# A change to a kernel

A Trainium2 kernel in raw Bass. Each change is traced through the code before it is run; then its result is given, and at the end why.

## The inputs

From the reference program:

~~~python
kernel_name = 'mk_decoder_postln_d1_seqx_r8_56c187'
~~~

The reference program's inputs, by name, type and shape:

~~~text
x: float32 [16, 128, 128]
ctx_1024: float32 [16, 128, 128]
L0_attn_W_Q: float32 [16, 64, 128]
L0_attn_b_Q: float32 [16, 64]
L0_attn_W_K: float32 [16, 64, 128]
L0_attn_b_K: float32 [16, 64]
L0_attn_W_V: float32 [16, 64, 128]
L0_attn_b_V: float32 [16, 64]
L0_attn_W_O: float32 [16, 128, 64]
L0_attn_b_O: float32 [128]
L0_xattn_Wq: float32 [1024, 128]
L0_xattn_bq: float32 [1024]
L0_xattn_Wk: float32 [1024, 128]
L0_xattn_bk: float32 [1024]
L0_xattn_Wv: float32 [1024, 128]
L0_xattn_bv: float32 [1024]
L0_xattn_Wo: float32 [128, 1024]
L0_xattn_bo: float32 [128]
L0_ffn_routing_token: float32 [128]
L0_ffn_light_gamma: float32 [128]
L0_ffn_light_w1: float32 [128, 64]
L0_ffn_light_b1: float32 [64]
L0_ffn_light_w2: float32 [64, 128]
L0_ffn_light_b2: float32 [128]
L0_ffn_heavy_gamma: float32 [128]
L0_ffn_heavy_w1: float32 [128, 512]
L0_ffn_heavy_b1: float32 [512]
L0_ffn_heavy_w2: float32 [512, 128]
L0_ffn_heavy_b2: float32 [128]
~~~

## The kernel

This version passes the check below. Parts that the changes do not touch are left out, as marked.

~~~python
from contextlib import ExitStack
import concourse.bass as bass
from concourse import mybir
B, T, D = 16, 128, 128
H, DH = 16, 64
HD = H * DH
NC = HD // 128
HALF = T // 2
IH, J, K = 2, 4, 8
FH, FL = 512, 64
NF = FH // 128 + 1
GB = 4
BANK = 512
EPS = 1e-5
NG = B // GB
def build(nc, x_nat, x_t, ctx_t, w_qk, w_v, w_o, b_qk, b_v, b_o,
          w2_q, w2_k, w2_v, w2_o, b2_q, b2_k, b2_v, b2_o,
          w_up, g_light, g_heavy, w_down, w_down_light, b_up, bd_light, bd_heavy,
          ident_in, perm_in, mask_in, out):
    fp32 = mybir.dt.float32
    fp32r = mybir.dt.float32r
    ALU = mybir.AluOpType
    ACT = mybir.ActivationFunctionType
    AX = mybir.AxisListType
    ctx = ExitStack()
    with ctx:
        def sb(name, shape, dtype=fp32):
            return ctx.enter_context(nc.sbuf_tensor(name, shape, dtype))
        def sem(name):
            return ctx.enter_context(nc.semaphore(name))
# ... lines 31 to 64 left out
        row_sum = sb("row_sum", [T, H])
        row_inv = sb("row_inv", [T, H])
# ... lines 67 to 80 left out
        s2 = sb("s2", [128, IH * K * H])
# ... lines 82 to 84 left out
        pb = sb("pb", [128, IH * J * 2 * K * H])
        ot2 = sb("ot2", [128, K * H * 8])
        t2 = sb("t2", [T, D])
        st2 = sb("st2", [T, 6])
# ... lines 89 to 104 left out
        rs3 = sb("rs3", [T, GB])
        wqk, wv, wk2, wv2 = pb, pt, ot2, v2
        ps = ctx.enter_context(nc.psum_tensor("ps", [128, 8 * BANK], fp32))
        def bank(n, cols=BANK, banks=1):
            return ps[:, n * BANK:n * BANK + (banks - 1) * BANK + cols]
        T_BANK = [7, 0, 1, 6]
        V_BANK = [7, 0]
        PV_BANK = [1, 6]
        S_BANK = [7, 0, 1, 6]
        V2, O, PT2, X1T, PV2, Q2, O2, S2 = [2, 3], 4, 5, 2, [3, 4], [5, 2], 3, 4
        BLOCK_BANKS = {"A": [4, 5, 2, 3], "B": [2, 3, 4, 5], "C": [2, 3, 4, 5], "D": [2, 3, 4, 5],
                       "E": [2, 3, 4, 5], "F": [2, 3, 4, 5]}
        def dve_count(group, blk, r):
            return 8 * group + 2 * "ABCD".index(blk) + r + 1
        def k2_dve_count(group, blk, r):
            return 4 * group + 2 * "EF".index(blk) + r + 1
        def k2_act_count(group, blk, r):
            return 4 * group + 2 * "EF".index(blk) + r - 1
        def k2_half(c, h2, pp, kt2, src):
            return (kt2[64 * pp:64 * pp + 64, :].rearrange("p (b g t) -> p b g t", b=GB, g=H)[:, :, 2 * c + h2, :],
                    src.rearrange("p (b e t) -> p b e t", b=GB, e=2)[64 * h2:64 * h2 + 64, :, pp, :])
        def act_count(group, blk, r):
            return 8 * group + 2 * "ABCD".index(blk) + r - 1
        H_BANK, X2T_BANK, Y_BANK = [0, 1], 6, 7
        in_xres = [sem(f"in_xres{i}") for i in range(2)]
        in_xg, in_cg = sem("in_xg"), sem("in_cg")
        in_wqk = [sem(f"in_wqk{i}") for i in range(4)]
        in_bqk = sem("in_bqk")
        in_wv = sem("in_wv")
        in_ident = sem("in_ident")
        in_bv = sem("in_bv")
        in_wo = sem("in_wo")
        in_bo = sem("in_bo")
        in_perm = sem("in_perm")
# ... lines 139 to 150 left out
        mm_qk, mm_v, mm_s, mm_t, mm_pv, mm_o = (sem(n) for n in ("mm_qk", "mm_v", "mm_s", "mm_t", "mm_pv", "mm_o"))
        mm_x1t, mm_k2, mm_q2, mm_v2, mm_s2 = (sem(n) for n in ("mm_x1t", "mm_k2", "mm_q2", "mm_v2", "mm_s2"))
        mm_pt2, mm_pv2, mm_o2, mm_x2t = (sem(n) for n in ("mm_pt2", "mm_pv2", "mm_o2", "mm_x2t"))
        mm_h, mm_y = sem("mm_h"), sem("mm_y")
        qk_by_dve, qk_by_act = sem("qk_by_dve"), sem("qk_by_act")
        v_ready, max_ready, exp_ready = (sem(n) for n in ("v_ready", "max_ready", "exp_ready"))
        inv_ready, p_ready, pt_ready, ot_ready = (sem(n) for n in ("inv_ready", "p_ready", "pt_ready", "ot_ready"))
        xres_ready, sum1_ready, stats1_ready, mv1_ready = (sem(n) for n in ("xres_ready", "sum1_ready", "stats1_ready", "mv1_ready"))
        ve1_ready, rs1_ready, x1_ready, x1b_ready, x1t_ready = (sem(n) for n in ("ve1_ready", "rs1_ready", "x1_ready", "x1b_ready", "x1t_ready"))
        k2_by_dve, k2_by_act = sem("k2_by_dve"), sem("k2_by_act")
        q2_ready, v2s_ready, s2_ready = (sem(n) for n in ("q2_ready", "v2s_ready", "s2_ready"))
        mx2_ready, sub2_ready, exp2_ready, sum2_ready, inv2_ready, p2_ready = (
            sem(n) for n in ("mx2_ready", "sub2_ready", "exp2_ready", "sum2_ready", "inv2_ready", "p2_ready"))
        pb_ready, ot2_ready = sem("pb_ready"), sem("ot2_ready")
        sum2x_ready, stats2_ready, mv2_ready, ve2_ready, rs2_ready = (
            sem(n) for n in ("sum2x_ready", "stats2_ready", "mv2_ready", "ve2_ready", "rs2_ready"))
        x2_ready, ss_ready, ssm_ready, rn_ready, xn_ready, xnt_ready, x2b_ready = (
            sem(n) for n in ("x2_ready", "ss_ready", "ssm_ready", "rn_ready", "xn_ready", "xnt_ready", "x2b_ready"))
        zeroed, half_set, bq_scaled, wup_scaled, bd_summed = (sem(n) for n in ("zeroed", "half_set", "bq_scaled", "wup_scaled", "bd_summed"))
        ht_ready, y_read, stats3_ready, mv3_ready, ve3_ready, rs3_ready, out_ready = (
            sem(n) for n in ("ht_ready", "y_read", "stats3_ready", "mv3_ready", "ve3_ready", "rs3_ready", "out_ready"))
        block = ctx.enter_context(nc.Block())
        FIRST_LOOPED, LAST_LOOPED, LAST = 3, 14, B + 1
        def run_steps(eng, step):
            for s in range(FIRST_LOOPED):
                step(s, s // 2, s // GB, s % GB, s < B, 1 <= s <= B, s >= 2)
            with eng.Fori(0, (LAST_LOOPED + 1 - FIRST_LOOPED) // GB) as i:
                for n in range(FIRST_LOOPED, FIRST_LOOPED + GB):
                    step(GB * i + n, GB // 2 * i + n // 2, i + n // GB, n % GB, True, True, True)
            for s in range(LAST_LOOPED + 1, LAST):
                step(s, s // 2, s // GB, s % GB, s < B, 1 <= s <= B, s >= 2)
        SPLITS = ([(wqk, wqk_hi, wqk_lo, u, in_wqk[u]) for u in range(4)] + [(wv, wv_hi, wv_lo, u, in_wv) for u in range(2)] +
# ... lines 183 to 185 left out
        def _(sp):
            sp.dma_start(xg[:], x_t[0]).then_inc(in_xg, 16)
            for u in range(4):
                sp.dma_start(wqk[:, u * BANK:(u + 1) * BANK], w_qk[:, u * BANK:(u + 1) * BANK]).then_inc(in_wqk[u], 16)
            sp.dma_start(wv[:, 0:HD], w_v).then_inc(in_wv, 16)
            sp.dma_start(cg[:], ctx_t[0]).then_inc(in_cg, 16)
# ... lines 192 to 195 left out
            sp.dma_start(wo2[:], w2_o).then_inc(in_wo2, 16)
            def step(s, h, g, phase, a, bc, d):
                b_par = 1 - phase % 2
                if phase == 3 and not isinstance(s, int):
# ... lines 200 to 202 left out
                    sp.dma_start(cg[:], ctx_t[bass.ds(g + 1, 1)].rearrange("g p t -> p (g t)")).then_inc(in_cg, 16)
                if a and bc and not (isinstance(s, int) and s == B - 1):
                    sp.wait_ge(sum1_ready, s)
                    sp.dma_start(xres[b_par][:], x_nat[bass.ds(s + 1, 1)].rearrange("b p t -> p (b t)")).then_inc(in_xres[b_par], 16)
                if bc:
                    if d:
                        sp.wait_ge(mm_pv2, 2 * s - 2)
                    else:
                        sp.wait_ge(v2s_ready, 2 * s)
# ... lines 212 to 227 left out
        def _(pool):
# ... lines 229 to 234 left out
            for tile, src in ((bdl_row[:], bd_light.partition_broadcast(128)), (bdh_row[:], bd_heavy.partition_broadcast(128)),
                              (gam[:, 0:1], g_light), (gam[:, 1:2], g_heavy), (wup[:], w_up),
                              (wdn[:], w_down), (wdl[:], w_down_light), (bup[:], b_up)):
                pool.dma_start(tile, src).then_inc(in_ffn, 16)
            pool.wait_ge(in_bo, 16)
            pool.wait_ge(in_ffn, 8 * 16)
# ... lines 241 to 243 left out
            pool.wait_ge(in_bo2, 16)
            s2v = s2[:].rearrange("p (i g) -> p i g", g=H)
            def softmax2(s):
                pool.wait_ge(mx2_ready, s - 1)
                nc.gpsimd.tensor_tensor(s2v, s2v, mx2[:].unsqueeze(2).to_broadcast([128, IH * K, H]),
                                        ALU.subtract).then_inc(sub2_ready, 1)
                pool.wait_ge(inv2_ready, s - 1)
                nc.gpsimd.tensor_tensor(s2v, s2v, inv2[:].unsqueeze(2).to_broadcast([128, IH * K, H]),
                                        ALU.mult).then_inc(p2_ready, 1)
            def rstd2(s):
                pool.wait_ge(mv2_ready, s - 1)
                nc.gpsimd.tensor_tensor(ve2[:], mv2[:, 1:2], eps[:, 0:1], ALU.add).then_inc(ve2_ready, 1)
                pool.wait_ge(ve2_ready, s - 1)
                nc.gpsimd.tensor_tensor(rs2[:], ve2[:], minus_half[:, 0:1], ALU.pow).then_inc(rs2_ready, 1)
            def rms2(s):
                pool.wait_ge(ssm_ready, s - 1)
                nc.gpsimd.tensor_tensor(rn[:], ssm[:], minus_half[:, 0:1], ALU.pow).then_inc(rn_ready, 1)
                nc.gpsimd.tensor_tensor(x2b[:, bass.ds((s - 2) * D, D)], x2[:], bdl_row[:], ALU.add).then_inc(x2b_ready, 1)
            def step(s, h, g, phase, a, bc, d):
# ... lines 263 to 266 left out
                if d:
                    softmax2(s)
                if bc:
                    pool.wait_ge(mv1_ready, s)
                    nc.gpsimd.tensor_tensor(ve1[:], mv1[:, 1:2], eps[:, 0:1], ALU.add).then_inc(ve1_ready, 1)
                    pool.wait_ge(ve1_ready, s)
                    nc.gpsimd.tensor_tensor(rs1[:], ve1[:], minus_half[:, 0:1], ALU.pow).then_inc(rs1_ready, 1)
                    pool.wait_ge(x1_ready, s)
                    nc.gpsimd.tensor_tensor(x1b[b_par][:], x1[:], bo2_row[:], ALU.add).then_inc(x1b_ready, 1)
                for half in range(2):
                    if a:
                        pool.wait_ge(inv_ready, 2 * s + half + 1)
                        ph = p[:, half * 8 * T:(half + 1) * 8 * T].rearrange("q (h k) -> q h k", h=8)
                        nc.gpsimd.tensor_tensor(ph, ph, row_inv[:, 8 * half:8 * half + 8].unsqueeze(2).to_broadcast([T, 8, T]),
                                                ALU.mult).then_inc(p_ready, 1)
                    if d and half == 0:
                        rstd2(s)
                if d:
                    rms2(s)
            run_steps(pool, step)
            for g in range(B // GB):
                if g == 0:
                    softmax2(LAST)
                if g == 2:
                    rstd2(LAST)
                    rms2(LAST)
                pool.wait_ge(mv3_ready, g + 1)
                nc.gpsimd.tensor_tensor(ve3[:], mv3[:].rearrange("p (b m) -> p b m", m=2)[:, :, 1], eps[:], ALU.add).then_inc(ve3_ready, 1)
                pool.wait_ge(ve3_ready, g + 1)
                nc.gpsimd.tensor_tensor(rs3[:], ve3[:], minus_half[:], ALU.pow).then_inc(rs3_ready, 1)
        @block.scalar
        def _(act):
            for tile, src, s_in in ((bqk[:], b_qk, in_bqk), (xres[0][:], x_nat[0], in_xres[0]), (ident[:], ident_in, in_ident),
                                    (bv[:], b_v, in_bv), (perm[:], perm_in, in_perm), (bk2[:], b2_k, in_bqk2),
                                    (bq2[:], b2_q, in_bqk2), (mask[:], mask_in, in_mask), (xres[1][:], x_nat[1], in_xres[1])):
                act.dma_start(tile, src).then_inc(s_in, 16)
            def split_hi(n):
                tile, hi, _, u, loaded = SPLITS[n]
                act.wait_ge(loaded, 16)
                nc.scalar.activation(hi[:, u * BANK:(u + 1) * BANK], tile[:, u * BANK:(u + 1) * BANK], ACT.Copy).then_inc(w_hi, 1)
            def x_high(group):
                act.wait_ge(in_xg, 16 * group + 16)
                nc.scalar.activation(xg_hi[:], xg[:], ACT.Copy).then_inc(x_hi, 1)
            def c_high(group):
                act.wait_ge(in_cg, 16 * group + 16)
                nc.scalar.activation(cg_hi[:], cg[:], ACT.Copy).then_inc(c_hi, 1)
            def qk_out(group, blk):
                for r in (2, 3):
                    u = 4 * "ABCD".index(blk) + r
                    dst = (qt if u < NC else kt)[:, (u % NC) * GB * T:(u % NC + 1) * GB * T]
                    act.wait_ge(mm_qk, 16 * group + u + 1)
                    nc.scalar.activation(dst, bank(BLOCK_BANKS[blk][r]), ACT.Identity, bias=bqk[:, u:u + 1],
                                         scale=DH ** -0.5 if u < NC else 1.0).then_inc(qk_by_act, 1)
            def k2_out(group, blk):
                for r in (2, 3):
                    c = 4 * "EF".index(blk) + r
                    act.wait_ge(mm_k2, 8 * group + c + 1)
                    for h2 in range(2):
                        for pp in range(2):
                            dst, src = k2_half(c, h2, pp, kt2, bank(BLOCK_BANKS[blk][r]))
                            last = nc.scalar.activation(dst, src, ACT.Identity, bias=bk2[64 * h2:64 * h2 + 64, c:c + 1])
                    last.then_inc(k2_by_act, 1)
            def exp2(s):
                act.wait_ge(sub2_ready, s - 1)
                nc.scalar.activation(s2[:], s2[:], ACT.Exp, scale=DH ** -0.5).then_inc(exp2_ready, 1)
            def regrouped(s, ih):
                act.wait_ge(mm_pv2, 2 * (s - 2) + ih + 1)
                nc.scalar.activation(
                    ot2[:].rearrange("p (k h e) -> p k h e", k=K, h=H)[:, :, :, ih * J:(ih + 1) * J].rearrange("p k h j -> p j k h"),
                    bank(PV2[ih]).rearrange("p (j k h) -> p j k h", j=J, k=K), ACT.Copy).then_inc(ot2_ready, 1)
            def normed_x2(s):
                act.wait_ge(rn_ready, s - 1)
                nc.scalar.activation(xn[:], x2[:], ACT.Copy, scale=rn[:, 0:1]).then_inc(xn_ready, 1)
            def x2_transposed(s, where):
                act.wait_ge(mm_x2t, s - 1)
                nc.scalar.activation(xnt[:, bass.ds((s - 2) * T, T)], bank(where, T), ACT.Copy).then_inc(xnt_ready, 1)
            def step(s, h, g, phase, a, bc, d):
                par, b_par = phase % 2, 1 - phase % 2
                def transposed(u):
                    act.wait_ge(mm_t, 4 * s - 4 + u + 1)
                    nc.scalar.activation(pt[:, u * BANK:(u + 1) * BANK], bank(T_BANK[u]), ACT.Copy).then_inc(pt_ready, 1)
                def exponentials(q):
                    act.wait_ge(max_ready, 4 * s + q + 1)
                    for pos in range(4):
                        hd = 8 * (q // 2) + 2 * pos + q % 2
                        last = nc.scalar.activation(p[:, hd * T:(hd + 1) * T], bank(S_BANK[q])[:, pos * T:(pos + 1) * T], ACT.Exp,
                                                    bias=neg_max[:, hd:hd + 1], accum_out=row_sum[:, hd:hd + 1])
                    last.then_inc(exp_ready, 1)
                static = isinstance(s, int)
                if static and s == 0:
                    x_high(0)
                    split_hi(0)
                    split_hi(1)
                    act.wait_ge(bq_scaled, 1)
                    qk_out(0, "A")
                    split_hi(2)
                    qk_out(0, "B")
                    split_hi(3)
                if bc:
                    transposed(0)
                    transposed(1)
                if phase == 0 and a:
                    qk_out(g, "C")
                if static and s == 0:
                    split_hi(4)
                    split_hi(5)
                if bc:
                    transposed(2)
                    transposed(3)
# ... lines 376 to 378 left out
                    qk_out(g, "D")
                if phase == 1 and a:
                    k2_out(g, "F")
                if static and s == 0:
                    c_high(0)
                    split_hi(6)
                    split_hi(7)
                if a:
                    for u in range(2):
                        act.wait_ge(mm_v, 2 * s + u + 1)
                        nc.scalar.activation(v[par][:, u * BANK:(u + 1) * BANK], bank(V_BANK[u]), ACT.Copy).then_inc(v_ready, 1)
                if not static or s > 2:
                    x2_transposed(s - 1, V_BANK[0])
                if a:
                    exponentials(0)
                if phase == 0 and bc and a:
                    act.wait_ge(mm_v2, 2 * s)
                    c_high(g)
                if bc:
                    act.wait_ge(mm_x1t, s)
                    nc.scalar.activation(x1t[:], bank(X1T, T), ACT.Copy).then_inc(x1t_ready, 1)
                if a:
                    exponentials(1)
                if phase == 3 and not static:
                    act.wait_ge(mm_v, 2 * s + 2)
                    x_high(g + 1)
                if a:
                    exponentials(2)
                if d:
                    regrouped(s, 0)
                if a:
                    exponentials(3)
                if d:
                    regrouped(s, 1)
                if phase == 3 and not static:
                    qk_out(g + 1, "A")
                if static and s == 0:
                    split_hi(8)
                    split_hi(9)
                if bc:
                    act.wait_ge(mm_s2, s)
                    sp2 = bank(S2, BANK, 2).rearrange("p (i g j) -> p i g j", g=H, j=J)
                    for j in range(J):
                        last = nc.scalar.activation(s2[32 * j:32 * j + 32, :].rearrange("p (i g) -> p i g", g=H),
                                                    sp2[32 * j:32 * j + 32, :, :, j], ACT.Copy)
                    last.then_inc(s2_ready, 1)
                if d:
                    normed_x2(s)
                if phase == 3 and not static:
                    qk_out(g + 1, "B")
                if phase == 0 and a:
                    if static and s == 0:
                        act.wait_ge(in_bqk2, 32)
                    k2_out(g, "E")
            run_steps(act, step)
            act.wait_ge(in_ffn, 8 * 16)
            for g in range(B // GB):
                if g == 0:
                    exp2(LAST)
                    x2_transposed(LAST - 1, X2T_BANK)
                if g == 1:
                    regrouped(LAST, 0)
                    regrouped(LAST, 1)
                if g == 3:
                    normed_x2(LAST)
                    x2_transposed(LAST, X2T_BANK)
                for c in range(NF):
                    m = 128 if c < NF - 1 else FL
                    act.wait_ge(mm_h, NF * g + c + 1)
                    nc.scalar.activation(ht[c][0:m, :], bank(H_BANK[(NF * g + c) % 2])[0:m, :], ACT.Gelu,
                                         bias=bup[0:m, c:c + 1]).then_inc(ht_ready, 1)
        @block.vector
        def _(dve):
            dve.wait_ge(in_bqk, 16)
            nc.vector.tensor_scalar(bqk[:, 0:NC], bqk[:, 0:NC], DH ** -0.5, None, ALU.mult).then_inc(bq_scaled, 1)
            dve.wait_ge(bq_scaled, 1)
            s2v = s2[:].rearrange("p (i g) -> p i g", g=H)
            def split_lo(n):
                tile, hi, lo, u, _ = SPLITS[n]
                cols = slice(u * BANK, (u + 1) * BANK)
                dve.wait_ge(w_hi, n + 1)
                nc.vector.tensor_tensor(lo[:, cols], tile[:, cols], hi[:, cols].bitcast(fp32), ALU.subtract).then_inc(w_lo, 1)
            def x_low(group):
                dve.wait_ge(x_hi, group + 1)
                nc.vector.tensor_tensor(xg_lo[:], xg[:], xg_hi[:].bitcast(fp32), ALU.subtract).then_inc(x_lo, 1)
            def c_low(group):
                dve.wait_ge(c_hi, group + 1)
                nc.vector.tensor_tensor(cg_lo[:], cg[:], cg_hi[:].bitcast(fp32), ALU.subtract).then_inc(c_lo, 1)
            def qk_out(group, blk):
                for r in (0, 1):
                    u = 4 * "ABCD".index(blk) + r
                    dst = (qt if u < NC else kt)[:, (u % NC) * GB * T:(u % NC + 1) * GB * T]
                    dve.wait_ge(mm_qk, 16 * group + u + 1)
                    nc.vector.tensor_scalar(dst, bank(BLOCK_BANKS[blk][r]), DH ** -0.5 if u < NC else 1.0, bqk[:, u:u + 1],
                                            ALU.mult, ALU.add).then_inc(qk_by_dve, 1)
            def k2_out(group, blk):
                for r in (0, 1):
                    c = 4 * "EF".index(blk) + r
                    dve.wait_ge(mm_k2, 8 * group + c + 1)
                    for h2 in range(2):
                        for pp in range(2):
                            dst, src = k2_half(c, h2, pp, kt2, bank(BLOCK_BANKS[blk][r]))
                            last = nc.vector.tensor_scalar(dst, src, bk2[64 * h2:64 * h2 + 64, c:c + 1], None, ALU.add)
                    last.then_inc(k2_by_dve, 1)
            def max2(s):
                dve.wait_ge(s2_ready, s - 1)
                nc.vector.reduce_max(mx2[:], s2v, AX.X).then_inc(mx2_ready, 1)
            def sums2(s):
                dve.wait_ge(exp2_ready, s - 1)
                nc.vector.reduce_sum(sum2[:], s2v, AX.X).then_inc(sum2_ready, 1)
                dve.wait_ge(sum2_ready, s - 1)
                nc.vector.reciprocal(inv2[:], sum2[:]).then_inc(inv2_ready, 1)
            def block_diagonal(s, ih):
                dve.wait_ge(mm_pt2, s - 1)
                o = pb[:, ih * 1024:(ih + 1) * 1024].rearrange("p (q k h) -> p q k h", q=2 * J, k=K)
                i = bank(PT2)[:, ih * 128:(ih + 1) * 128].rearrange("p (q h) -> p q h", h=H)
                nc.vector.tensor_tensor(o, i.unsqueeze(2).to_broadcast([128, 2 * J, K, H]),
                                        mask[:].unsqueeze(1).unsqueeze(3).to_broadcast([128, 2 * J, K, H]),
                                        ALU.mult).then_inc(pb_ready, 1)
            def stats2(s, par):
                dve.wait_ge(mm_o2, s - 1)
                dve.wait_ge(x1b_ready, s - 1)
                nc.vector.tensor_tensor(t2[:], bank(O2, D), x1b[par][:], ALU.add).then_inc(sum2x_ready, 1)
                dve.wait_ge(sum2x_ready, s - 1)
                nc.vector.bn_stats(st2[:], t2[:]).then_inc(stats2_ready, 1)
                dve.wait_ge(bq_scaled, 1)
                dve.wait_ge(stats2_ready, s - 1)
                nc.vector.bn_aggr(mv2[:], st2[:]).then_inc(mv2_ready, 1)
            def x2_out(s):
                dve.wait_ge(rs2_ready, s - 1)
                nc.vector.tensor_scalar(x2[:], t2[:], mv2[:, 0:1], rs2[:, 0:1], ALU.subtract, ALU.mult).then_inc(x2_ready, 1)
                dve.wait_ge(x2_ready, s - 1)
                nc.vector.tensor_tensor_reduce(out=sq[:], in0=x2[:], in1=x2[:], scale=1.0, scalar=0.0,
                                               op0=ALU.mult, op1=ALU.add, accum_out=ss[:, 0:1]).then_inc(ss_ready, 1)
                dve.wait_ge(ss_ready, s - 1)
                nc.vector.tensor_scalar(ssm[:], ss[:], 1e-24, None, ALU.max).then_inc(ssm_ready, 1)
            def step(s, h, g, phase, a, bc, d):
                par, b_par = phase % 2, 1 - phase % 2
                static = isinstance(s, int)
                def q2_out(u):
                    dve.wait_ge(mm_q2, 2 * s - 2 + u + 1)
                    src = bank(Q2[u]).rearrange("p (c e t) -> p c e t", c=4, e=2)
                    for h2 in range(2):
                        rows = slice(64 * h2, 64 * h2 + 64)
                        for pp in range(2):
                            o = qb[64 * pp:64 * pp + 64, :].rearrange("p (t e h) -> p t e h", e=2, h=H)[:, :, pp, 8 * u + h2:8 * u + 8:2]
                            last = nc.vector.tensor_tensor(o, src[rows, :, pp, :].rearrange("p c t -> p t c"),
                                                           bq2[rows, 4 * u:4 * u + 4].unsqueeze(1).to_broadcast([64, HALF, 4]), ALU.add)
                    last.then_inc(q2_ready, 1)
                def score_max(q):
                    first = 8 * (q // 2) + q % 2
                    dve.wait_ge(mm_s, 4 * s + q + 1)
                    nc.vector.reduce_max(neg_max[:, first:first + 7:2], bank(S_BANK[q]).rearrange("p (h k) -> p h k", h=4),
                                         AX.X, negate=True).then_inc(max_ready, 1)
# ... lines 533 to 553 left out
                if static and s == 0:
                    c_low(0)
                    split_lo(6)
                    split_lo(7)
                if bc:
                    if static and s == 1:
                        dve.wait_ge(in_bv, 16)
                    for u in range(2):
                        dve.wait_ge(mm_pv, 2 * s - 2 + u + 1)
                        nc.vector.tensor_tensor(ot[:, u * BANK:(u + 1) * BANK].rearrange("p (c t) -> p c t", c=4),
                                                bank(PV_BANK[u]).rearrange("p (c t) -> p c t", c=4),
                                                bv[:, 4 * u:4 * u + 4].unsqueeze(2).to_broadcast([128, 4, T]),
# ... lines 566 to 570 left out
                    for u in range(2):
                        dve.wait_ge(mm_v2, 2 * s - 2 + u + 1)
                        nc.vector.tensor_tensor(v2s[:, u * BANK:(u + 1) * BANK], bank(V2[u]),
                                                bv2_row[:, u * BANK:(u + 1) * BANK], ALU.add).then_inc(v2s_ready, 1)
                    dve.wait_ge(mm_o, s)
                    dve.wait_ge(xres_ready, s)
                    nc.vector.tensor_tensor(t1[:], bank(O, D), xres[b_par][:], ALU.add).then_inc(sum1_ready, 1)
                    dve.wait_ge(sum1_ready, s)
                    nc.vector.bn_stats(st1[:], t1[:]).then_inc(stats1_ready, 1)
                    dve.wait_ge(bq_scaled, 1)
                    dve.wait_ge(stats1_ready, s)
                    nc.vector.bn_aggr(mv1[:], st1[:]).then_inc(mv1_ready, 1)
                if d:
                    dve.wait_ge(in_mask, 16)
                    block_diagonal(s, 0)
                if bc:
                    dve.wait_ge(rs1_ready, s)
                    nc.vector.tensor_scalar(x1[:], t1[:], mv1[:, 0:1], rs1[:, 0:1], ALU.subtract, ALU.mult).then_inc(x1_ready, 1)
                if a:
                    score_max(0)
                    score_max(1)
                if d:
                    block_diagonal(s, 1)
                if a:
                    score_max(2)
                    score_max(3)
                if phase == 3 and not static:
                    x_low(g + 1)
                if phase == 0 and a and bc:
                    c_low(g)
                if bc:
                    if static and s == 1:
                        dve.wait_ge(zeroed, 1)
                        dve.wait_ge(in_bqk2, 32)
                    q2_out(0)
                if a:
                    dve.wait_ge(exp_ready, 4 * s + 2)
                    nc.vector.reciprocal(row_inv[:, 0:8], row_sum[:, 0:8]).then_inc(inv_ready, 1)
                if bc:
                    q2_out(1)
                if d:
                    stats2(s, par)
                if phase == 3 and not static:
                    qk_out(g + 1, "A")
                if d:
                    x2_out(s)
                if a:
                    dve.wait_ge(exp_ready, 4 * s + 4)
                    nc.vector.reciprocal(row_inv[:, 8:16], row_sum[:, 8:16]).then_inc(inv_ready, 1)
                if static and s == 0:
                    split_lo(8)
                    split_lo(9)
                    dve.wait_ge(in_bqk2, 32)
                if phase == 0 and a:
                    k2_out(g, "E")
                if phase == 3 and not static:
                    qk_out(g + 1, "B")
                if static and s == 1:
                    dve.wait_ge(in_ffn, 8 * 16)
                    nc.vector.tensor_scalar(wup[:, 0:FH], wup[:, 0:FH], gam[:, 1:2], D ** 0.5, ALU.mult, ALU.mult).then_inc(wup_scaled, 1)
                    nc.vector.tensor_scalar(wup[:, FH:FH + FL], wup[:, FH:FH + FL], gam[:, 0:1], D ** 0.5, ALU.mult, ALU.mult).then_inc(wup_scaled, 1)
            run_steps(dve, step)
            def norm3(g):
                t3v = t3[:].rearrange("p (b d) -> p b d", b=GB)
                dve.wait_ge(x2b_ready, GB * (g + 1))
                dve.wait_ge(mm_y, g + 1)
                if g:
                    dve.wait_ge(out_ready, g)
                nc.vector.tensor_tensor(t3[:], bank(Y_BANK), x2b[:, g * (GB * D):(g + 1) * (GB * D)], ALU.add).then_inc(y_read, 1)
                dve.wait_ge(y_read, g + 1)
                for bb in range(GB):
                    last = nc.vector.bn_stats(st3[:, 6 * bb:6 * bb + 6], t3v[:, bb, :])
                last.then_inc(stats3_ready, 1)
                dve.wait_ge(stats3_ready, g + 1)
                for bb in range(GB):
                    last = nc.vector.bn_aggr(mv3[:, 2 * bb:2 * bb + 2], st3[:, 6 * bb:6 * bb + 6])
                last.then_inc(mv3_ready, 1)
                dve.wait_ge(rs3_ready, g + 1)
                for bb in range(GB):
                    col = (g * GB + bb) * D
                    last = nc.vector.tensor_scalar(x2b[:, col:col + D], t3v[:, bb, :], mv3[:, 2 * bb:2 * bb + 1],
                                                   rs3[:, bb:bb + 1], ALU.subtract, ALU.mult)
                last.then_inc(out_ready, 1)
            max2(LAST)
            sums2(LAST)
            block_diagonal(LAST, 0)
            block_diagonal(LAST, 1)
            norm3(0)
            norm3(1)
            stats2(LAST, LAST % 2)
            x2_out(LAST)
            norm3(2)
            norm3(3)
        @block.tensor
        def _(pe):
            def product3(out_cols, w_hi_cols, w_lo_cols, m_hi, m_lo):
                nc.tensor.matmul(out_cols, w_hi_cols, m_hi, start=True, stop=False)
                nc.tensor.matmul(out_cols, w_hi_cols, m_lo, start=False, stop=False)
                return nc.tensor.matmul(out_cols, w_lo_cols, m_hi, start=False, stop=True)
            def project_qk(group, blk, before):
                for r in range(4):
                    u = 4 * "ABCD".index(blk) + r
                    before(r)
                    cols = slice(u * 128, (u + 1) * 128)
                    product3(bank(BLOCK_BANKS[blk][r]), wqk_hi[:, cols], wqk_lo[:, cols], xg_hi[:], xg_lo[:]).then_inc(mm_qk, 1)
            def project_k2(group, blk, before):
                for r in range(4):
                    c = 4 * "EF".index(blk) + r
                    before(r)
                    cols = slice(c * 128, (c + 1) * 128)
                    product3(bank(BLOCK_BANKS[blk][r]), wk2_hi[:, cols], wk2_lo[:, cols], cg_hi[:], cg_lo[:]).then_inc(mm_k2, 1)
            def transpose_p2(s):
                pe.wait_ge(p2_ready, s - 1)
                for ih in range(IH):
                    last = nc.tensor.transpose(bank(PT2)[:, ih * 128:(ih + 1) * 128], s2[:, ih * 128:(ih + 1) * 128], ident[:])
                last.then_inc(mm_pt2, 1)
            def weighted_v2(s, ih):
                pe.wait_ge(pb_ready, 2 * (s - 2) + ih + 1)
                for q in range(2 * J):
                    pp = q % 2
                    last = nc.tensor.matmul(bank(PV2[ih])[64 * pp:64 * pp + 64, (q // 2) * 128:(q // 2 + 1) * 128],
                                            v2[:, (q * IH + ih) * DH:(q * IH + ih + 1) * DH],
                                            pb[:, (ih * 2 * J + q) * 128:(ih * 2 * J + q + 1) * 128], start=True, stop=True)
                last.then_inc(mm_pv2, 1)
            def project_o2(s):
                pe.wait_ge(ot2_ready, 2 * (s - 2) + 2)
                for k in range(K):
                    last = nc.tensor.matmul(bank(O2, D), ot2[:, k * 128:(k + 1) * 128], wo2[:, k * D:(k + 1) * D],
                                            start=k == 0, stop=k == K - 1)
                last.then_inc(mm_o2, 1)
            def transpose_x2(s, where):
                pe.wait_ge(xn_ready, s - 1)
                nc.tensor.transpose(bank(where, T), xn[:], ident[:]).then_inc(mm_x2t, 1)
            def step(s, h, g, phase, a, bc, d):
                par, b_par = phase % 2, 1 - phase % 2
                static = isinstance(s, int)
                late = not static or s > 2
                def read(r, before):
                    group, blk = before
                    if r < 2:
                        pe.wait_ge(qk_by_dve, dve_count(group, blk, r))
                    else:
                        pe.wait_ge(qk_by_act, act_count(group, blk, r))
                def read_k2(r, blk):
                    if r < 2:
                        pe.wait_ge(k2_by_dve, k2_dve_count(g, blk, r))
                    else:
                        pe.wait_ge(k2_by_act, k2_act_count(g, blk, r))
                def ring_wait(r):
                    if phase == 0 and a:
                        read(r, (g, "D"))
                    elif phase == 1 and a:
                        read_k2(r, "F")
                    elif r == 2:
                        pe.wait_ge(s2_ready, s - 1)
                def transpose_p(u):
                    if u % 2 == 0:
                        pe.wait_ge(p_ready, 2 * s - 2 + u // 2 + 1)
                    for i in range(4):
                        hd = 4 * u + i
                        last = nc.tensor.transpose(bank(T_BANK[u])[:, i * T:(i + 1) * T], p[:, hd * T:(hd + 1) * T], ident[:])
                    last.then_inc(mm_t, 1)
                if static and s == 0:
                    pe.wait_ge(x_lo, 1)
                    pe.wait_ge(w_lo, WQK_SPLIT[0])
                    project_qk(0, "A", lambda r: None)
# ... lines 737 to 739 left out
                if static and s == 1:
                    pe.wait_ge(in_ident, 16)
                if bc:
                    transpose_p(0)
                    transpose_p(1)
                if phase == 0 and a:
                    project_qk(g, "C", lambda r: read(r, (g, "B")))
                    if static and s == 0:
                        pe.wait_ge(w_lo, WQK_SPLIT[3])
                if bc:
                    transpose_p(2)
                    transpose_p(3)
# ... lines 752 to 755 left out
                if a:
                    if static and s == 0:
                        pe.wait_ge(w_lo, WV_SPLIT)
                    if bc:
                        pe.wait_ge(pt_ready, 4 * s - 4 + 2)
                    own = slice(phase * T, (phase + 1) * T)
                    for u in range(2):
                        cols = slice(u * BANK, (u + 1) * BANK)
                        nc.tensor.matmul(bank(V_BANK[u]), xg_lo[:, own], wv_hi[:, cols], start=True, stop=False)
                        nc.tensor.matmul(bank(V_BANK[u]), xg_hi[:, own], wv_hi[:, cols], start=False, stop=False)
# ... lines 766 to 823 left out
                def project_q2(u):
                    for c in range(4):
                        last = nc.tensor.matmul(bank(Q2[u])[:, c * T:(c + 1) * T],
                                                wq2[:, (4 * u + c) * 128:(4 * u + c + 1) * 128], x1t[:], start=True, stop=True)
                    last.then_inc(mm_q2, 1)
# ... lines 829 to 832 left out
                if bc:
                    if static and s == 1:
                        pe.wait_ge(in_wq2, 16)
                    if d:
                        pe.wait_ge(pb_ready, 2 * (s - 2) + 2)
                    pe.wait_ge(x1t_ready, s)
                    project_q2(0)
# ... lines 840 to 847 left out
                if phase == 3 and not static:
                    pe.wait_ge(x_lo, g + 2)
                    after = [lambda: None, lambda: pe.wait_ge(q2_ready, 2 * s - 1), lambda: pe.wait_ge(q2_ready, 2 * s),
                             lambda: pe.wait_ge(sum2x_ready, s - 1)]
                    project_qk(g + 1, "A", lambda r: after[r]())
                    read(0, (g + 1, "A"))
                    read(1, (g + 1, "A"))
                if bc:
# ... lines 856 to 860 left out
                    for i in range(IH * K):
                        last = nc.tensor.matmul(bank(S2, BANK, 2)[:, i * H * J:(i + 1) * H * J],
                                                qb[:, i * 128:(i + 1) * 128],
                                                kt2[:].rearrange("p (b g t) -> p b g t", b=GB, g=H)[:, (phase - 1) % GB, :, J * i:J * i + J], start=True, stop=True)
                    last.then_inc(mm_s2, 1)
                if phase == 3 and not static:
                    project_qk(g + 1, "B", lambda r: read(r + 2, (g + 1, "A")) if r < 2 else pe.wait_ge(s2_ready, s))
                if phase == 0 and a:
                    if static and s == 0:
                        pe.wait_ge(w_lo, WK2_SPLIT)
                    pe.wait_ge(c_lo, g + 1)
                    def before_e(r):
                        if static and s == 0:
                            read(r, (0, "D"))
                        elif r == 1:
                            pe.wait_ge(sum2x_ready, s - 1)
                        elif r >= 2:
                            pe.wait_ge(s2_ready, s)
                    project_k2(g, "E", before_e)
            run_steps(pe, step)
            def up(g, c):
                m = 128 if c < NF - 1 else FL
                nc.tensor.matmul(bank(H_BANK[(NF * g + c) % 2])[0:m, :], wup[:, c * 128:c * 128 + m],
                                 xnt[:, g * (GB * T):(g + 1) * (GB * T)], start=True, stop=True).then_inc(mm_h, 1)
            def down(g, c):
                m = 128 if c < NF - 1 else FL
                pe.wait_ge(ht_ready, NF * g + c + 1)
                if c == 0 and g:
                    pe.wait_ge(y_read, g)
                for bb in range(GB):
                    w = wdn[:, c * D:(c + 1) * D] if c < NF - 1 else wdl[:]
                    last = nc.tensor.matmul(bank(Y_BANK)[:, bb * D:(bb + 1) * D], ht[c][0:m, bb * T:(bb + 1) * T], w,
                                            start=c == 0 and bb == 0, stop=c == NF - 1, skip_group_check=True)
                return last
# ... lines 895 to 915 left out
def kernel(x, ctx_1024, L0_attn_W_Q, L0_attn_b_Q, L0_attn_W_K, L0_attn_b_K, L0_attn_W_V, L0_attn_b_V, L0_attn_W_O,
# ... lines 917 to 922 left out
    def a(z):
        return np.ascontiguousarray(np.asarray(z))
    def chunks(z):
        return a(np.asarray(z).reshape(-1, 128).T)
# ... lines 927 to 967 left out
    args = {n: nc.dram_tensor(n, z.shape, mybir.dt.from_np(z.dtype), kind="ExternalInput").ap() for n, z in arrays.items()}
    out = nc.dram_tensor("out", (B, T, D), mybir.dt.float32, kind="ExternalOutput").ap()
# ... lines 970 to 973 left out
~~~

## The check

Each version is built for the chip and then run in the instruction-level simulator with its race detector on. The run must end, and the outputs must be finite and agree with the reference within bounds. A version can fail by a data race, a semaphore race, a deadlock, NaN or inf, wrong values, a read of memory that it has not written, or a refusal by the build. The simulator fills memory that was never written with NaN and refuses most reads of bytes that still belong to an earlier tile. The race detector takes semaphore waits and drains, with what follows from them, as order. Queue order serves between TensorE's matmuls and transposes, except in the row-tile case below; on another engine it does not order a compute instruction's write after an earlier compute instruction's read, whatever the distance. It also counts as data races, when nothing orders them, two engines on one PSUM bank and 32-partition quadrant, reads included; two matmuls from different row tiles of one tiling mode into one bank and quadrant; and two Pool instructions in which different Q7 cores both read or both write the same 16 partitions, the cores being counted from each operand's start partition. A wait on an engine's compute instruction covers its earlier compute instructions. Most reads of SBUF or PSUM bytes last written under another tensor's name are refused, padding included.

## Change 1, to the kernel above

~~~diff
--- before.py
+++ after.py
@@ -123,6 +123,9 @@
         def k2_half(c, h2, pp, kt2, src):
             return (kt2[64 * pp:64 * pp + 64, :].rearrange("p (b g t) -> p b g t", b=GB, g=H)[:, :, 2 * c + h2, :],
                     src.rearrange("p (b e t) -> p b e t", b=GB, e=2)[64 * h2:64 * h2 + 64, :, pp, :])
+        def ot2_half(ih):
+            return (ot2[:].rearrange("p (k h e) -> p k h e", k=K, h=H)[:, :, :, ih * J:(ih + 1) * J].rearrange("p k h j -> p j k h"),
+                    bank(PV2[ih]).rearrange("p (j k h) -> p j k h", j=J, k=K))
         def act_count(group, blk, r):
             return 8 * group + 2 * "ABCD".index(blk) + r - 1
         H_BANK, X2T_BANK, Y_BANK = [0, 1], 6, 7
@@ -161,7 +164,7 @@
         q2_ready, v2s_ready, s2_ready = (sem(n) for n in ("q2_ready", "v2s_ready", "s2_ready"))
         mx2_ready, sub2_ready, exp2_ready, sum2_ready, inv2_ready, p2_ready = (
             sem(n) for n in ("mx2_ready", "sub2_ready", "exp2_ready", "sum2_ready", "inv2_ready", "p2_ready"))
-        pb_ready, ot2_ready = sem("pb_ready"), sem("ot2_ready")
+        pb_ready, ot2_by_act, ot2_by_dve = sem("pb_ready"), sem("ot2_by_act"), sem("ot2_by_dve")
         sum2x_ready, stats2_ready, mv2_ready, ve2_ready, rs2_ready = (
             sem(n) for n in ("sum2x_ready", "stats2_ready", "mv2_ready", "ve2_ready", "rs2_ready"))
         x2_ready, ss_ready, ssm_ready, rn_ready, xn_ready, xnt_ready, x2b_ready = (
@@ -279,9 +282,8 @@
                         ph = p[:, half * 8 * T:(half + 1) * 8 * T].rearrange("q (h k) -> q h k", h=8)
                         nc.gpsimd.tensor_tensor(ph, ph, row_inv[:, 8 * half:8 * half + 8].unsqueeze(2).to_broadcast([T, 8, T]),
                                                 ALU.mult).then_inc(p_ready, 1)
-                    if d and half == 0:
-                        rstd2(s)
-                if d:
+                if d:
+                    rstd2(s)
                     rms2(s)
             run_steps(pool, step)
             for g in range(B // GB):
@@ -329,11 +331,10 @@
             def exp2(s):
                 act.wait_ge(sub2_ready, s - 1)
                 nc.scalar.activation(s2[:], s2[:], ACT.Exp, scale=DH ** -0.5).then_inc(exp2_ready, 1)
-            def regrouped(s, ih):
-                act.wait_ge(mm_pv2, 2 * (s - 2) + ih + 1)
-                nc.scalar.activation(
-                    ot2[:].rearrange("p (k h e) -> p k h e", k=K, h=H)[:, :, :, ih * J:(ih + 1) * J].rearrange("p k h j -> p j k h"),
-                    bank(PV2[ih]).rearrange("p (j k h) -> p j k h", j=J, k=K), ACT.Copy).then_inc(ot2_ready, 1)
+            def regrouped(s):
+                act.wait_ge(mm_pv2, 2 * (s - 2) + 1)
+                dst, src = ot2_half(0)
+                nc.scalar.activation(dst, src, ACT.Copy).then_inc(ot2_by_act, 1)
             def normed_x2(s):
                 act.wait_ge(rn_ready, s - 1)
                 nc.scalar.activation(xn[:], x2[:], ACT.Copy, scale=rn[:, 0:1]).then_inc(xn_ready, 1)
@@ -388,6 +389,7 @@
                         act.wait_ge(mm_v, 2 * s + u + 1)
                         nc.scalar.activation(v[par][:, u * BANK:(u + 1) * BANK], bank(V_BANK[u]), ACT.Copy).then_inc(v_ready, 1)
                 if not static or s > 2:
+                    normed_x2(s - 1)
                     x2_transposed(s - 1, V_BANK[0])
                 if a:
                     exponentials(0)
@@ -402,28 +404,16 @@
                 if phase == 3 and not static:
                     act.wait_ge(mm_v, 2 * s + 2)
                     x_high(g + 1)
+                if d:
+                    regrouped(s)
                 if a:
                     exponentials(2)
-                if d:
-                    regrouped(s, 0)
-                if a:
                     exponentials(3)
-                if d:
-                    regrouped(s, 1)
                 if phase == 3 and not static:
                     qk_out(g + 1, "A")
                 if static and s == 0:
                     split_hi(8)
                     split_hi(9)
-                if bc:
-                    act.wait_ge(mm_s2, s)
-                    sp2 = bank(S2, BANK, 2).rearrange("p (i g j) -> p i g j", g=H, j=J)
-                    for j in range(J):
-                        last = nc.scalar.activation(s2[32 * j:32 * j + 32, :].rearrange("p (i g) -> p i g", g=H),
-                                                    sp2[32 * j:32 * j + 32, :, :, j], ACT.Copy)
-                    last.then_inc(s2_ready, 1)
-                if d:
-                    normed_x2(s)
                 if phase == 3 and not static:
                     qk_out(g + 1, "B")
                 if phase == 0 and a:
@@ -435,10 +425,10 @@
             for g in range(B // GB):
                 if g == 0:
                     exp2(LAST)
+                    normed_x2(LAST - 1)
                     x2_transposed(LAST - 1, X2T_BANK)
                 if g == 1:
-                    regrouped(LAST, 0)
-                    regrouped(LAST, 1)
+                    regrouped(LAST)
                 if g == 3:
                     normed_x2(LAST)
                     x2_transposed(LAST, X2T_BANK)
@@ -480,6 +470,10 @@
                             dst, src = k2_half(c, h2, pp, kt2, bank(BLOCK_BANKS[blk][r]))
                             last = nc.vector.tensor_scalar(dst, src, bk2[64 * h2:64 * h2 + 64, c:c + 1], None, ALU.add)
                     last.then_inc(k2_by_dve, 1)
+            def regrouped(s):
+                dve.wait_ge(mm_pv2, 2 * (s - 2) + 2)
+                dst, src = ot2_half(1)
+                nc.vector.tensor_copy(dst, src).then_inc(ot2_by_dve, 1)
             def max2(s):
                 dve.wait_ge(s2_ready, s - 1)
                 nc.vector.reduce_max(mx2[:], s2v, AX.X).then_inc(mx2_ready, 1)
@@ -583,11 +577,12 @@
                 if d:
                     dve.wait_ge(in_mask, 16)
                     block_diagonal(s, 0)
+                if a:
+                    score_max(0)
                 if bc:
                     dve.wait_ge(rs1_ready, s)
                     nc.vector.tensor_scalar(x1[:], t1[:], mv1[:, 0:1], rs1[:, 0:1], ALU.subtract, ALU.mult).then_inc(x1_ready, 1)
                 if a:
-                    score_max(0)
                     score_max(1)
                 if d:
                     block_diagonal(s, 1)
@@ -606,17 +601,26 @@
                 if a:
                     dve.wait_ge(exp_ready, 4 * s + 2)
                     nc.vector.reciprocal(row_inv[:, 0:8], row_sum[:, 0:8]).then_inc(inv_ready, 1)
+                if d:
+                    regrouped(s)
                 if bc:
                     q2_out(1)
+                if a:
+                    dve.wait_ge(exp_ready, 4 * s + 4)
+                    nc.vector.reciprocal(row_inv[:, 8:16], row_sum[:, 8:16]).then_inc(inv_ready, 1)
                 if d:
                     stats2(s, par)
                 if phase == 3 and not static:
                     qk_out(g + 1, "A")
                 if d:
                     x2_out(s)
-                if a:
-                    dve.wait_ge(exp_ready, 4 * s + 4)
-                    nc.vector.reciprocal(row_inv[:, 8:16], row_sum[:, 8:16]).then_inc(inv_ready, 1)
+                if bc:
+                    dve.wait_ge(mm_s2, s)
+                    sp2 = bank(S2, BANK, 2).rearrange("p (i g j) -> p i g j", g=H, j=J)
+                    for j in range(J):
+                        last = nc.vector.tensor_copy(s2[32 * j:32 * j + 32, :].rearrange("p (i g) -> p i g", g=H),
+                                                    sp2[32 * j:32 * j + 32, :, :, j])
+                    last.then_inc(s2_ready, 1)
                 if static and s == 0:
                     split_lo(8)
                     split_lo(9)
@@ -656,6 +660,7 @@
             block_diagonal(LAST, 0)
             block_diagonal(LAST, 1)
             norm3(0)
+            regrouped(LAST)
             norm3(1)
             stats2(LAST, LAST % 2)
             x2_out(LAST)
@@ -693,7 +698,8 @@
                                             pb[:, (ih * 2 * J + q) * 128:(ih * 2 * J + q + 1) * 128], start=True, stop=True)
                 last.then_inc(mm_pv2, 1)
             def project_o2(s):
-                pe.wait_ge(ot2_ready, 2 * (s - 2) + 2)
+                pe.wait_ge(ot2_by_act, s - 1)
+                pe.wait_ge(ot2_by_dve, s - 1)
                 for k in range(K):
                     last = nc.tensor.matmul(bank(O2, D), ot2[:, k * 128:(k + 1) * 128], wo2[:, k * D:(k + 1) * D],
                                             start=k == 0, stop=k == K - 1)
@@ -721,6 +727,8 @@
                         read(r, (g, "D"))
                     elif phase == 1 and a:
                         read_k2(r, "F")
+                    elif r == 1 and late:
+                        pe.wait_ge(sum2x_ready, s - 2)
                     elif r == 2:
                         pe.wait_ge(s2_ready, s - 1)
                 def transpose_p(u):
~~~

### Trace

**Step 1. Hunks in order.**
- `ot2_half(ih)` names the ot2 half and its `PV2` bank (3 or 4).
- `ot2_ready` becomes `ot2_by_act` and `ot2_by_dve`.
- Pool: `rstd2(s)` moves behind the second p multiply.
- ACT: `regrouped(s)` keeps half 0 only and moves before `exponentials(2)`.
- ACT: `normed_x2(s - 1)` now stands in step s before `x2_transposed(s - 1)`; the S2 copy leaves ACT.
- ACT tail: `normed_x2(LAST - 1)` and one `regrouped(LAST)`.
- DVE: new `regrouped(s)` for half 1; `score_max(0)` before x1; second reciprocal before `stats2`; S2 copy after `x2_out`; tail `regrouped(LAST)` between `norm3(0)` and `norm3(1)`.
- PE: `project_o2` waits on both ot2 semaphores; `ring_wait` gains `sum2x_ready, s - 2` for r == 1.

**Step 2. ot2 operands and counts.** The DVE copy writes `p j k h` with j step 1, k step 128, h step 8 elements, from 512 fp32 of bank 4: one PSUM input, an SBUF output, three free dims, legal. ACT writes e = 0..3 and DVE e = 4..7, so no bytes are shared. At s=2 each engine increments to 1 and PE waits for 1; at s=9, 8 and 8; at s=17, 16 and 16. Each semaphore has one incrementing engine.

**Step 3. May either ot2 write overtake an old read?** `project_o2(s-1)` reads ot2 on PE. Both writers wait on `mm_pv2` of step s, from a later PE instruction, which covers it. At s=2 the older content is wk2: `split_hi` reads lie behind `w_hi`, waited on by DVE; `split_lo` reads lie behind `w_lo`, waited on by PE before E. The first `mm_pv2` follows that. Closed.

**Step 4. PSUM after the split.** ACT reads bank 3, DVE bank 4. O2 is bank 3 and `project_o2` waits for both halves before writing it. Later S2 (banks 4 and 5) and "A" at bank 4 (`lambda: None`) rely on `project_o2` having been issued; its call is in left-out lines, but "A" r=3 waits for `sum2x_ready, s - 1`, which needs this step's `mm_o2`, and PE queue order fits an earlier place.

**Step 5. S2 copy on DVE.** It waits `mm_s2, s`, then writes s2 in quadrants 32j. The old s2 was read by `transpose_p2(s)` on PE, before `mm_s2`. DVE's own old reads in `max2` and `sums2` need more than queue order: `inv2_ready` goes to Pool, `p2_ready` to PE, then `mm_s2` back to DVE. That closes them. Counts: step 1 brings `s2_ready` to 1, and `max2(2)` waits for 1.

Can it block? In phase 3, s=7: PE issues A, then `read(0..1, (2, "A"))`, then S2. DVE issues `qk_out(2, "A")` before `x2_out` and the copy, so `mm_s2` can come. PE's B r=2 waits `s2_ready` 7, and DVE copies before `qk_out B`. In phase 0, s=4: E r=2 waits `s2_ready` 4, and the copy stands before `k2_out(g, "E")`. No cycle. The removed ACT wait on `mm_s2`: kt2 writes by ACT in E wait on `mm_k2`, behind S2 on PE.

**Step 6. x2 now read one step later.** ACT reads x2 for s-1 in step s. Can `x2_out(s)` overwrite it first? DVE's second reciprocal waits `exp_ready, 4 * s + 4` and now precedes `stats2` and `x2_out`; ACT signals it after `normed_x2(s - 1)`. At s=16 there are no exponentials, but `q2_out(0)` waits `mm_q2`, PE waited `x1t_ready`, and ACT signals that after `normed_x2(15)`. At s=17, `norm3(0)` waits `mm_y`, which needs ht tiles issued after `normed_x2(16)`. The same paths order t2 and mv2 rewrites after the earlier `x2_out`, since normed_x2 waited rn, which waited ssm.

rn is rewritten by Pool only after `ssm_ready` of the new step, behind the same point. xn is rewritten after ACT's own wait on `mm_x2t` for the former row.

**Step 7. xn coverage and blocking.** s=3 norms row index 2, s=16 norms 15, the tail norms 16 and 17: each once, `xn_ready` equal to s-1 each time. `rn_ready` for s-1 comes from Pool's step s-1, which needs nothing from ACT's later step. ACT first finishes the v evacuations, then norms. PE's `transpose_x2` call is left out; it shares bank 7 with V and its evacuation follows the v evacuations, so a place behind both V products fits.

**Step 8. Pool order.** `rstd2(s)` now follows `inv_ready, 2 * s + 2`. DVE issues that before `stats2`, and neither needs rs2. Then `mv2_ready` and rs2 follow, and `x2_out` proceeds. Had the reciprocal stayed last, this would be a cycle: DVE in `x2_out` and Pool on `inv_ready`. The diff moves both.

**Step 9. `score_max(0)` before x1.** Its neg_max bytes were last read by ACT in step s-1; DVE waited `exp_ready` at the end of that step. Could PE need x1 before scores of q=0? Those PE lines are left out. ACT runs `exponentials(0)` before waiting `mm_x1t`, consistent with scores first. No printed line closes this wholly, nor shows a cycle.

**Step 10. Earlier regroup waits.** ACT waits the first `mm_pv2` before `exponentials(2)`; it needs `pb_ready` from `block_diagonal(s, 0)`, before all score maxima on DVE. DVE waits the second after `block_diagonal(s, 1)` and `q2_out(0)`; the latter needs x1t, which ACT issued before its regroup. `q2_out(1)` follows, and PE's A r=2 waits on it only later. No printed cycle.

**Step 11. ring_wait.** At s=3, r=1 asks `sum2x_ready` 1, given by `stats2(2)` in step 2. At s=16 phase 0 without a, it asks 14, given in step 15. It orders bank 3 reuse after DVE's O2 read, replacing the xn path that moved later. In phases 0 and 1 the D and F reads gate r=1.

**Step 12. Tail.** ACT runs exp2, `normed_x2(16)`, `x2_transposed(16)`, then gelu for g=0, needing only DVE's `max2` and finished Pool work. DVE's half 1 waits behind `norm3(0)`, hence `mm_y` 1. PE's tail is left out; ACT's half at g == 1 and `stats2(LAST)` after `norm3(1)` fit a `project_o2(LAST)` behind the first down product. Banks 3 and 4 do not meet 0, 1, 6, 7.

**Step 13. Weighing.** No race or count error appears in printed lines. The riskiest new access is the late x2 read, closed by `exp_ready, 4 * s + 4` before `x2_out`. What remains is a possible deadlock in the left-out PE order, around `score_max(0)` and the tail regroup. A pass is forecast.

Verdict before the run: it passes the check (chance of passing: 82 in 100).

### Result

The version passed the check.

## Why change 1 passed

A near version failed with a data race:

~~~text
PsumBankConflict: PSUM bank conflict (core 0): PE WRITE(ps) and the earlier DVE READ(ps) both use PSUM bank 3, partitions 0-31, and nothing orders them: the earlier instruction is DVE instruction #100 and engine PE is only synchronized with DVE instructions through #99.
Prior Instruction I-1451 : DVE TensorTensor wait:S[x1b_ready]>=1 out=[dt.float32@t2_set:[[128, 128], [1, 128]]] in=[dt.float32@ps_set+1536:[[4096, 128], [1, 128]], dt.float32@x1b0_set:[[128, 128], [1, 128]]] op=AluOpType.add  update:S[sum2x_ready]++1
[cut]
~~~

From that version to this one:

~~~diff
--- before.py
+++ after.py
@@ -728,4 +728,6 @@
                     elif phase == 1 and a:
                         read_k2(r, "F")
+                    elif r == 1 and late:
+                        pe.wait_ge(sum2x_ready, s - 2)
                     elif r == 2:
                         pe.wait_ge(s2_ready, s - 1)
~~~

The weak place is PSUM bank 3. `O2` is bank 3, read in `stats2` by `bank(O2, D), x1b[par][:], ALU.add`; the next step's `ring_wait(1)` likely guards `V2[1]`, also bank 3, though its call is left out.

The kernel before the change had at least three indirect orders. ACT ran `normed_x2(s)` before the next step's `transposed(...)`, and PE waits on `pt_ready` before V. DVE ran its second reciprocal after `x2_out`, and `inv_ready` led through Pool to `p_ready` and `transpose_p(2)`. Pool also ran `rstd2(s)`, which waits on `mv2_ready`, before the second p multiply, so that `p_ready` covered `stats2` a second way. The change takes all three away: `normed_x2(s - 1)` moves behind the v copies, the reciprocal moves ahead of `stats2`, and `rstd2(s)` moves behind the second p multiply.

The near version shows it. DVE #100, waiting `x1b_ready` >= 1, is the `stats2` add at s=2, and PE is synchronized only through #99, likely the moved reciprocal. The sole differing lines are `elif r == 1 and late:` and `pe.wait_ge(sum2x_ready, s - 2)`. At s=3 that wait asks for 1, which #100 increments. It adds no cycle, since it looks one step back.

The deciding rule, that TensorE writing and VectorE reading one bank and quadrant must be ordered, is in the message and in the Trainium skill's PSUM page.

On a chip. No chip run of this version is shown, and a pass in the simulator leaves that open.

The trace in hindsight. Step 11 decided it: the new wait "orders bank 3 reuse after DVE's O2 read". Its account is incomplete, as it names the xn path but not the two paths to `p_ready`: the one from `inv_ready`, lost when the reciprocal moved, and the one from `mv2_ready`, lost when `rstd2(s)` moved.

Step 7, "row index 2": `normed_x2(2)` has argument 2, and `(s - 2) * T` puts it in block 0; `xn_ready` then stands at that argument less one, which is s-2 in step s. Step 9, "at the end of that step": the `exp_ready` wait now stands before `stats2`; the closure still holds. Step 12, "needing only DVE's `max2` and finished Pool work": `exp2(LAST)` also waits `sub2_ready` from Pool's tail `softmax2(LAST)`, and `x2_transposed` and the gelu wait on PE through `mm_x2t` and `mm_h`.

Steps 4, 7, 9 and 12 leaned on left-out PE order; step 3 also used the partly left-out `SPLITS`. The pass settles their deadlock and race doubts for the simulator.

To carry over. When a change moves an instruction on ACT, DVE or Pool that came after a PSUM read, list the PE waits that covered that read only through the old order, and check that some PE wait before the next PE write to the bank still covers the read, or give that write a wait of its own.
